# A change to a kernel

A Trainium2 kernel in Tile. Each change is traced through the code before it is run; then its result is given, and at the end why.

## The inputs

From the reference program:

~~~python
kernel_name = 'mk_decoder_preln_d1_seqx_r8_3b52e6'
~~~

The reference program's inputs, by name, type and shape:

~~~text
x: float32 [16, 64, 256]
ctx_512: float32 [16, 64, 64]
L0_attn_wq_codes: float32 [256, 2048]
L0_attn_wq_scales: float32 [8, 2048]
L0_attn_bq: float32 [2048]
L0_attn_wk_codes: float32 [256, 2048]
L0_attn_wk_scales: float32 [8, 2048]
L0_attn_bk: float32 [2048]
L0_attn_wv_codes: float32 [256, 2048]
L0_attn_wv_scales: float32 [8, 2048]
L0_attn_bv: float32 [2048]
L0_attn_wo_codes: float32 [2048, 256]
L0_attn_wo_scales: float32 [64, 256]
L0_attn_bo: float32 [256]
L0_xattn_Wq: float32 [2048, 256]
L0_xattn_w_kc_q: float32 [16, 128, 192]
L0_xattn_w_kc_kv: float32 [16, 128, 64]
L0_xattn_W_qr: float32 [16, 192, 64]
L0_xattn_W_kr: float32 [16, 64, 64]
L0_xattn_Wo: float32 [256, 2048]
L0_ffn_Wg: float32 [16, 256]
L0_ffn_W1: float32 [16, 176, 256]
L0_ffn_W3: float32 [16, 176, 256]
L0_ffn_W2: float32 [16, 256, 176]
L0_ffn_Ws1: float32 [352, 256]
L0_ffn_Ws3: float32 [352, 256]
L0_ffn_Ws2: float32 [256, 352]
~~~

## The kernel

This version passes the check below. Parts that the changes do not touch are left out, as marked.

~~~python
from contextlib import ExitStack, contextmanager
import concourse.bass as bass
import concourse.tile as tile
from concourse import mybir
from concourse.masks import make_identity
from concourse._compat import with_exitstack
F32 = mybir.dt.float32
F32R = mybir.dt.float32r
U32 = mybir.dt.uint32
I32 = mybir.dt.int32
AF = mybir.ActivationFunctionType
ALU = mybir.AluOpType
AX = mybir.AxisListType
B, S, D = 16, 64, 256
NT = B * S
NI = NT // 128
NH, HD = 16, 128
GH = 2
NG = NH // GH
DC, DCQ, R = 64, 192, 64
HQ = DCQ // 2
NQ = NH // 4
E, INTER, NGRP, TOPK, TOPKG = 16, 176, 4, 4, 2
SLOTS = 384
SHI = 2 * INTER
EPS = 1e-5
W_UP = 2 * 3 * 128
W_COLS = W_UP + 2 * D
ROW = D + E
BIG = 1e38
FAR = 65536.0
PIECES = (
# ... lines 33 to 40 left out
BLOCK_HEADS = ((0, 1), (1, 2), (2, 3))
EARLY = {7: 1, 8: 1, 9: 1, 10: 1, 11: 1, 12: 1, 14: 1, 15: 2, 16: 2, 17: 1, 18: 2}
RAW = {"wq": 1024, "wkq": 768, "wqr": 768, "wkr": 256, "wkv": 256, "wot": 1024}
@with_exitstack
def decoder_layer(ctx: ExitStack, tc: tile.TileContext, a: dict, out: bass.AP):
    nc = tc.nc
    PSUM = bass.MemoryType.PSUM
    const = ctx.enter_context(tc.tile_pool(name="const", bufs=1))
    acts = ctx.enter_context(tc.tile_pool(name="acts", bufs=1))
    small = ctx.enter_context(tc.tile_pool(name="small", bufs=3))
    dram = ctx.enter_context(tc.tile_pool(name="dram", bufs=1, space=bass.MemoryType.DRAM))
    ps_mm = ctx.enter_context(tc.tile_pool(name="ps_mm", bufs=4, space=PSUM))
    ps_at = ctx.enter_context(tc.tile_pool(name="ps_at", bufs=2, space=PSUM))
    ps_av = ctx.enter_context(tc.tile_pool(name="ps_av", bufs=2, space=PSUM))
    xw = ctx.enter_context(tc.tile_pool(name="xw", bufs=2))
    def mm_tile(rows=128, cols=512):
        return ps_mm.tile([128, 512], F32, tag="mm", name="mm")[:rows, :cols]
    def at_tile(shape):
        return ps_at.tile(shape, F32, tag="at", name="at")
    def av_tile():
        return ps_av.tile([128, 512], F32, tag="av", name="av")
    @contextmanager
    def after(*instructions):
        with ExitStack() as order:
            for ins in instructions:
                order.enter_context(tc.issue_after(ins))
            yield
    def matmuls(ps, pairs):
        for n, (l, r) in enumerate(pairs):
            m = nc.tensor.matmul(ps, lhsT=l, rhs=r, start=(n == 0), stop=(n == len(pairs) - 1))
        return m.ins
    def three(left, right):
        return [(left[0], right[0]), (left[0], right[1]), (left[1], right[0])]
    def parts_of(src, hi, lo, eng=None):
        nc.scalar.copy(hi, src)
        return (eng or nc.vector).tensor_tensor(lo, src, hi, ALU.subtract).ins
    x_pairs = [acts.tile([128, 2, D], F32, tag=f"x{n}", name=f"x{n}") for n in range(NI // 2)]
    x = [t[:, i, :] for t in x_pairs for i in range(2)]
    for i in range(4):
        (nc.scalar if i % 2 else nc.sync).dma_start(
            out=x[i], in_=a["x"][i * 128 : (i + 1) * 128, :]
        )
# ... lines 83 to 87 left out
    ident = const.tile([128, 128], F32, tag="ident", name="ident")
    make_identity(nc, ident)
    idle = av_tile()
    def turn_idly(times):
        for n in range(times):
            nc.tensor.transpose(idle[:, n % 4 * 128 : n % 4 * 128 + 128], ident, ident)
    turn_idly(22)
    half_power = const.tile([128, 4], F32, tag="half_power", name="half_power")
    nc.gpsimd.memset(half_power, -0.5)
    bqkv = const.tile([128, 3, NH], F32, tag="bqkv", name="bqkv")
    bo = const.tile([128, D], F32, tag="bo", name="bo")
    rope_q = const.tile([128, 3, 4, S], F32, tag="rope_q", name="rope_q")
    rope_k = const.tile([128, 2, DC], F32, tag="rope_k", name="rope_k")
    pts = [const.tile([128, 8, 2, S], F32, tag=f"pt{n}", name=f"pt{n}") for n in range(3)]
    zeros = const.tile([128, D], F32, tag="zeros", name="zeros")
    for t in (*pts, zeros):
        nc.gpsimd.memset(t, 0.0)
    n_pt, pn_turned = [0], []
    def load_constants():
        nc.sync.dma_start(out=bo, in_=a["bo"].partition_broadcast(128))
        nc.sync.dma_start(out=rope_q, in_=a["rope_q"])
        nc.sync.dma_start(out=rope_k, in_=a["rope_k"])
    variances, rstds, shifts, highs, lows = [], [], [], [], []
    norms, scaled, turned, silus, exps, softened = [], [], [], [], [], []
    def layernorm_t(which, halves=(0, 1), rows=None, meanwhile=None):
        xn_t = []
        order = ExitStack()
        for half in halves:
            mv = small.tile([128, 4, 2], F32, tag="ln_mv", name="ln_mv")
            for k in range(4):
                st = small.tile([128, 6], F32, tag="ln_st", name="ln_st")
# ... lines 119 to 122 left out
            var = small.tile([128, 4], F32, tag="ln_var", name="ln_var")
# ... lines 124 to 126 left out
            rstd = small.tile([128, 4], F32, tag="ln_rstd", name="ln_rstd")
            rstds.append(nc.gpsimd.tensor_tensor(rstd, var, half_power, ALU.pow).ins)
            shift = small.tile([128, 4], F32, tag="ln_shift", name="ln_shift")
# ... lines 130 to 138 left out
            for k in range(4):
                t = rows[k] if rows else small.tile([128, D], F32, tag="ln_x", name="ln_x", bufs=4)
# ... lines 141 to 155 left out
            parts = [
                acts.tile([128, 2, 512], F32R, tag=f"xn{half}{n}", name=f"xn{half}{n}_{which}")
# ... lines 158 to 183 left out
    xd = dram.tile([TOPK * NT + (E - 1) * SLOTS, ROW], F32, tag="xd", name="xd")
    yd = dram.tile([(E - 1) * SLOTS + TOPK * NT, D], F32, tag="yd", name="yd")
    def side_by_side(sent, others):
        for other in others:
            tc.declare_no_dep(sent, other, reason="each writes rows of its own")
        others.append(sent)
    def behind(read, writes):
        for w in writes:
            tc.add_manual_dep(
                read,
                w.name,
                mybir.DependencyInfo(mybir.DependencyClass.Sync, mybir.DependencyReason.DATA),
                reason="it reads rows of each",
            )
    def clear_slots(part, parts):
        n_in, n_out = (E - 1) * SLOTS, TOPK * NT
        for rows, first, n, p in ((xd, n_out, n_in, 80), (yd, n_in, n_out, 128)):
# ... lines 201 to 210 left out
        )
    def weight_parts(src, t, w, down_lo):
        nc.sync.dma_start(out=t, in_=src)
        nc.scalar.copy(w[0], t)
        for eng, cols in (
            (nc.vector, slice(0, W_UP)),
            (down_lo, slice(W_UP, W_COLS)),
        ):
            eng.tensor_tensor(w[1][:, cols], t[:, cols], w[0][:, cols], ALU.subtract)
        return w
    def expert_up(w, xs, n):
        ps = [mm_tile(cols=n) for _ in range(3)]
        return ps, [expert_up_part(k, w, xs, t) for k, t in enumerate(ps)][-1]
    def expert_up_part(k, w, xs, ps):
        pairs = []
        for c in range(2):
            cols = slice((c * 3 + k) * 128, (c * 3 + k + 1) * 128)
            pairs += three([p[:, cols] for p in w], [p[:, c, :] for p in xs])
        return matmuls(ps, pairs)
# ... lines 230 to 242 left out
    with ExitStack() as attn:
        soft = attn.enter_context(tc.tile_pool(name="soft", bufs=3))
        raw = attn.enter_context(tc.tile_pool(name="raw", bufs=1))
        xc = attn.enter_context(tc.tile_pool(name="xc", bufs=1))
        def softmax(sc, scale, eng=None):
            shape = [128, 8, S]
            m = small.tile([128, 8], F32, tag="sm_m", name="sm_m")
            nc.vector.tensor_reduce(m, sc, AX.X, ALU.max)
            p = soft.tile(shape, F32, tag="p", name="p")
            s = small.tile([128, 8], F32, tag="sm_s", name="sm_s")
# ... lines 253 to 264 left out
            pn = soft.tile(shape, F32, tag="pn", name="pn")
# ... lines 266 to 270 left out
            return pn
        def transposed(pn):
            ps = at_tile([128, 8, S])
            for n in range(4):
                last = nc.tensor.transpose(
                    ps[:, 2 * n : 2 * n + 2, :].rearrange("p a q -> p (a q)"),
                    pn[:, 2 * n : 2 * n + 2, :].rearrange("p a k -> p (a k)"),
                    ident,
                )
            pn_turned[:] = [last.ins]
            pt = pts[n_pt[0] % len(pts)]
            n_pt[0] += 1
            nc.scalar.copy(pt[:S, :, 0, :], ps[:S])
            pn_turned.append(nc.scalar.copy(pt[S:, :, 1, :], ps[S:]).ins)
            return pt
        kv = xc.tile([128, NI, DC], F32, tag="kv", name="kv")
        kv_bd = xc.tile([128, B, 2, S], F32, tag="kv_bd", name="kv_bd")
        def raw_tile(tag, shape):
            n = shape[1] * shape[2]
            t = raw.tile([128, RAW[tag]], F32, tag=tag, name=tag)
            return t[: shape[0], :n].rearrange("p (a b) -> p a b", a=shape[1])
# ... lines 292 to 299 left out
            def table(k, cols):
                return rope_k[:, k : k + 1, cols].broadcast_to([128, NI, cols.stop - cols.start])
# ... lines 302 to 324 left out
        def quad_steps(qd, weights, pool):
# ... lines 326 to 340 left out
            w_s = pool.tile([128, 3, 2, 2, DC], F32, tag="w_s", name="w_s")
            nc.gpsimd.memset(w_s, 0.0)
            yield
            w_q = [
                pool.tile([128, 2, 2, 4 * HQ], F32R, tag=f"w_q{n}", name=f"w_q{n}")
# ... lines 346 to 385 left out
            w_o = [pool.tile([128, 2, D], F32R, tag=f"w_o{n}", name=f"w_o{n}") for n in range(2)]
# ... lines 387 to 399 left out
        weights, quad_loads = {}, []
        def early_steps():
            yield from context_steps()
            yield from quad_steps(0, weights, xw)
            yield from quad_steps(1, weights, xw)
        early = early_steps()
        with tc.tile_pool(name="sw", bufs=2, side="right") as sw, tc.tile_pool(name="sa", bufs=2, side="right") as sa:
            loads, upto_head, loaded, mults, adds = [], [], {}, {}, []
            def load_weights(gr, names):
                for n in names:
                    k = "qkvo".index(n)
                    code = sw.tile([128, 2, 256], F32, tag="code", name="code", bufs=3)
                    scale = sw.tile([128, 2, 256], F32, tag="scale", name="scale", bufs=3)
                    nc.sync.dma_start(out=code, in_=a["codes"][gr, :, k])
                    load = nc.sync.dma_start(
                        out=scale,
                        in_=a["scales"][gr, :, k].unsqueeze(1).broadcast_to([16, 8, 2, 256]),
                    )
                    loads.append(load.ins)
                    loaded.setdefault(gr, {})[n] = code, scale
            def multiply(gr, names, *order):
                for n in names:
                    w = sw.tile([128, 2, 256], F32R, tag=f"w{n}", name=f"w{n}")
                    eng = nc.vector if n in "qk" or n == "v" and gr == 0 else nc.gpsimd
                    with after(*order):
                        mults[n] = eng.tensor_tensor(w, *loaded[gr].pop(n), ALU.mult).ins
                    ws.setdefault(gr, {})[n] = w
            ws = {}
            def values_of(w):
                v = sa.tile([128, NI, GH * HD], F32, tag="v", name="v")
# ... lines 430 to 442 left out
            def head_qk(w, h, begun=None):
                qk = begun or [sa.tile([128, NT], F32, tag=f"{n}T", name=f"{n}T") for n in "qk"]
                if begun:
                    with after(head_qk_part(w, h, qk, 1, 0, xn_t[0])):
                        for which in range(2):
                            head_qk_part(w, h, qk, which, 1, xn_t[1])
                    return qk
                for which in range(2):
                    for half in range(2):
                        head_qk_part(w, h, qk, which, half, xn_t[half])
                return qk
# ... lines 454 to 487 left out
            def head_values(v, pt, h):
                k0 = (h % GH) * HD
                o = [sa.tile([128, NT], F32R, tag=f"o{n}", name=f"o{n}", bufs=4) for n in range(2)]
# ... lines 491 to 508 left out
            def project(w, os, tiles=range(NI)):
                for i in tiles:
                    ps = mm_tile(cols=D)
                    cols = slice(i * 128, (i + 1) * 128)
                    matmuls(
                        ps,
                        [(os[k][n][:, cols], w["o"][:, k, :]) for k in range(GH) for n in range(2)],
                    )
                    nc.vector.tensor_tensor(x[i], ps, x[i], ALU.add)
            vs, qks, pns, os, drawn, put_off = {}, {}, {}, {}, {}, []
            begun = []
            def first_queries(xn_h):
                with after(turned[-1]):
                    turn_idly(14)
                load_weights(0, "qk")
                multiply(0, "q", variances[1])
                multiply(0, "k", scaled[3], lows[1])
                nc.sync.dma_start(out=bqkv, in_=a["bqkv"])
                load_weights(0, "v")
                begun.extend(sa.tile([128, NT], F32, tag=f"{n}T", name=f"{n}T") for n in "qk")
                return head_qk_part(ws[0], 0, begun, 0, 0, xn_h)
# ... lines 530 to 581 left out
        fs = ctx.enter_context(
            tc.tile_pool(name="fs", bufs=1, side="right", reuse_waits="tile")
        )
        normed = [None, None]
        upto = fs.tile([128, 128], F32, tag="upto", name="upto")
        ones = fs.tile([128, 128], F32, tag="ones", name="ones")
        first_slot = fs.tile([128, 4, E], F32, tag="first_slot", name="first_slot")
        carry = fs.tile([128, 4 * E], F32, tag="carry", name="carry")
        spill = fs.tile([128, TOPK, NI], F32, tag="spill", name="spill")
        wg_p = fs.tile([128, 2, 2, E], F32R, tag="wg_p", name="wg_p")
        ws2_p = [fs.tile([128, 3, D], F32R, tag=f"ws2{n}", name=f"ws2{n}") for n in range(2)]
        ws13_p = []
        logits = [fs.tile([128, 4, E], F32, tag=f"lg{h}", name=f"lg{h}") for h in range(2)]
        over = [fs.tile([128, 4, E], F32, tag=f"over{h}", name=f"over{h}") for h in range(2)]
        selected = [fs.tile([128, 4, E], F32, tag=f"sel{h}", name=f"sel{h}") for h in range(2)]
        places = [fs.tile([128, 4, E], F32, tag=f"nth{h}", name=f"nth{h}") for h in range(2)]
        slots = [fs.tile([128, TOPK, 4], F32, tag=f"slot{h}", name=f"slot{h}") for h in range(2)]
        row_of = fs.tile([128, NI], F32, tag="row_of", name="row_of")
        targets = [fs.tile([128, TOPK, 4], U32, tag=f"to{h}", name=f"to{h}") for h in range(2)]
        before = fs.tile([128, NI + 1, E], F32, tag="before", name="before")
        def load_shared(raw_of):
# ... lines 603 to 615 left out
            for n in range(2):
                t = xw.tile([128, 2, 2, 4 * HQ], F32R, tag=f"w_q{n}", name=f"ws13{n}")
# ... lines 618 to 627 left out
        def token_rows(half):
            return [rows[half][k // 2][:, k % 2, :D] for k in range(4)]
        rows = [None, None]
        sent_rows, sent_for = [], [[] for _ in range(TOPK)]
        def best(vals, n, sel):
            m = sel.shape[2]
            top = fs.tile([128, 4, 8], F32, tag="top", name="top")
            left = fs.tile(list(vals.shape), F32, tag=f"left{m}", name=f"left{m}")
            for k in range(4):
                nc.vector.max(top[:, k, :], vals[:, k, :])
            nc.vector.memset(top[:, :, n:], -3 * BIG)
            for k in range(4):
                nc.vector.match_replace(left[:, k, :], top[:, k, :], vals[:, k, :], 3 * BIG)
            nc.vector.tensor_tensor(sel, left[:, :, :m], vals[:, :, :m], ALU.not_equal)
        def choices(nth, sel):
            ch = fs.tile([128, TOPK, 4, E], F32, tag="ch", name="ch")
            for k in range(TOPK):
                nc.vector.scalar_tensor_tensor(
                    ch[:, k], nth, k + 1.0, sel, ALU.is_equal, ALU.mult
                )
            return ch
        def choose(half):
# ... lines 650 to 665 left out
            groups = fs.tile([128, 4, NGRP + 6], F32, tag="groups", name="groups", bufs=2)
            nc.vector.memset(groups, -3 * BIG)
            nc.vector.tensor_reduce(groups[:, :, :NGRP], by_group, AX.X, ALU.max)
            limit = fs.tile([128, 4, NGRP], F32, tag="limit", name="limit")
            best(groups, TOPKG, limit)
            nc.vector.tensor_scalar(limit, limit, 2 * BIG, -BIG, ALU.mult, ALU.add)
            cand = fs.tile([128, 4, E + 4], F32, tag="cand", name="cand", bufs=2)
# ... lines 673 to 691 left out
            back = fs.tile([128, 4], F32, tag="back", name="back")
# ... lines 693 to 713 left out
            slot = fs.tile([128, 4, E], F32, tag="slot", name="slot")
# ... lines 715 to 718 left out
            of = fs.tile([128, TOPK, 4, E], F32, tag="of", name="of")
# ... lines 720 to 726 left out
        def send(half, choices=range(TOPK), waits=()):
            to = targets[half]
            for k in choices:
                for i in range(4):
                    sent = nc.gpsimd.indirect_dma_start(
                        out=xd[: TOPK * NT + (E - 1 - k) * SLOTS],
                        out_offset=bass.IndirectOffsetOnAxis(ap=to[:, k, i : i + 1], axis=0),
                        in_=rows[half][i // 2][:, i % 2, :],
                        in_offset=None,
                    ).ins
                    side_by_side(sent, sent_rows)
                    sent_for[k].append(sent)
                    behind(sent, waits)
        def slots_are_short():
            ps = av_tile()[:, :E]
            nc.tensor.matmul(ps, lhsT=ones, rhs=before[:, NI, :], start=True, stop=True)
            most = fs.tile([128, 1], F32, tag="most", name="most")
            nc.vector.tensor_reduce(most, ps[:, : E - 1], AX.X, ALU.max)
            short = fs.tile([128, 1], I32, tag="short", name="short")
            nc.vector.tensor_scalar(short, most, SLOTS + 0.5, None, ALU.is_gt)
            return nc.values_load(short[:1], min_val=0, max_val=1)
        def weights_without_slot(half, p):
            w = over[half]
            nc.vector.tensor_tensor(w, w, selected[half], ALU.mult)
            nc.vector.tensor_tensor(w, w, p, ALU.mult)
            return w
        def weights_of_choices(half):
            shape = [128, 4, E]
            lg = logits[half]
            m = fs.tile([128, 4], F32, tag="r_m", name="r_m")
            nc.vector.tensor_reduce(m, lg, AX.X, ALU.max)
            p = fs.tile(shape, F32, tag=f"r_p{half}", name=f"r_p{half}")
            nc.vector.tensor_tensor(p, lg, m.unsqueeze(2).broadcast_to(shape), ALU.subtract)
            exps.append(nc.scalar.activation(p, p, AF.Exp).ins)
            s = fs.tile([128, 4], F32, tag="r_s", name="r_s")
            nc.vector.tensor_reduce(s, p, AX.X, ALU.add)
            nc.vector.reciprocal(s, s)
            nc.vector.tensor_tensor(p, p, s.unsqueeze(2).broadcast_to(shape), ALU.mult)
            sel = selected[half]
            last = fs.tile([128, 4], F32, tag=f"cl{half}", name=f"cl{half}")
            nc.vector.tensor_tensor(last, sel[:, :, E - 1], p[:, :, E - 1], ALU.mult)
            nth = fs.tile(shape, F32, tag="slot", name="nth_back")
            nc.vector.tensor_tensor(
                nth, places[half], sel[:, :, E - 1 :].broadcast_to(shape), ALU.add
            )
            ch = choices(nth, sel)
            kept = fs.tile(shape, F32, tag="slot", name="kept")
            nc.vector.scalar_tensor_tensor(kept, over[half], 0.5, p, ALU.is_lt, ALU.mult)
            nc.vector.tensor_tensor(
                ch, ch, kept.unsqueeze(1).broadcast_to([128, TOPK, 4, E]), ALU.mult
            )
            w = fs.tile([128, TOPK, 4], F32, tag=f"cw{half}", name=f"cw{half}")
            nc.vector.tensor_reduce(w, ch, AX.X, ALU.add)
            return w, last, p
        def shared_up(half, k, pool):
            n = min(128, SHI - k * 128)
            cols = slice(k * 128, k * 128 + n)
            ps = []
            for w in range(2):
                t = mm_tile(rows=n)
                pairs = []
                for c in range(2):
                    pairs += three(
                        [p[:, w, c, cols] for p in ws13_p], [p[:, c, :] for p in normed[half]]
                    )
                matmuls(t, pairs)
                ps.append(t)
            g = pool.tile([128, 512], F32, tag=f"rt{k % 2}0", name="sg")[:n]
            silus.append(nc.scalar.activation(g, ps[0], AF.Silu).ins)
            if half == 0:
                return g, ps[1]
            h = pool.tile([128, 512], F32, tag=f"rt{k % 2}1", name="sh")[:n]
            nc.scalar.copy(h, ps[1])
            return g, h
        def shared_hidden(k, g, up, pool, h_p=None):
            n = min(128, SHI - k * 128)
            h = pool.tile([128, 512], F32, tag=f"rt{k % 2}0", name="sgh")[:n]
            nc.vector.tensor_tensor(h, up, g, ALU.mult)
            h_p = [
                t[:n]
                for t in h_p
                or [
                    pool.tile([128, 512], F32R, tag=f"c_t{m}", name=f"sh{m}", bufs=4)
                    for m in range(2)
                ]
            ]
            lows.append(parts_of(h, h_p[0], h_p[1]))
            return h_p
        def shared_output(half, hs):
            for k in range(4):
                ps = mm_tile(cols=D)
                cols = slice(k * 128, (k + 1) * 128)
                pairs = []
                for t, h_p in enumerate(hs):
                    n = min(128, SHI - t * 128)
                    pairs += three([p[:, cols] for p in h_p], [w[:n, t, :] for w in ws2_p])
                matmuls(ps, pairs)
                i = half * 4 + k
                nc.vector.tensor_tensor(x[i], ps, x[i], ALU.add)
        def add_last(half, k, ps):
            i = half * 4 + k
            nc.vector.scalar_tensor_tensor(
                x[i], ps, routed[half][1][:, k : k + 1], x[i], ALU.mult, ALU.add
            )
        routed = []
        with (
            tc.tile_pool(name="xb", bufs=1, reuse_waits="tile") as xb,
            tc.tile_pool(name="xa", bufs=2, reuse_waits="tile") as xa,
        ):
            def rope_table(t, k):
                return rope_q[:, t, k : k + 1, :].broadcast_to([128, 8, S])
            def rotated_queries(w_q, half, roped):
                for t in range(3):
                    m = []
                    for ab in range(2):
                        ps = mm_tile()
                        cols = slice(t * 128, (t + 1) * 128)
                        pairs = []
                        for c in range(2):
                            pairs += three(
                                [w[:, c, ab, cols] for w in w_q],
                                [p[:, c, :] for p in xn_t[half]],
                            )
                        asked = matmuls(ps, pairs)
                        ps3 = ps.rearrange("p (b s) -> p b s", s=S)
                        for k in range(2):
                            mt = xa.tile(
                                [128, 8, S], F32, tag=f"rt{ab}{k}", name=f"rt{ab}{k}"
                            )
                            factors = nc.vector.tensor_tensor(
                                mt, ps3, rope_table(t, 2 * ab + k), ALU.mult
                            )
                            m.append(mt)
                    for ab, (one, two, op) in enumerate(
                        ((m[0], m[3], ALU.subtract), (m[2], m[1], ALU.add))
                    ):
                        r = xa.tile([128, 512], F32, tag=f"roped{t}{ab}", name=f"roped{t}{ab}", bufs=1)
                        nc.gpsimd.tensor_tensor(
                            r.rearrange("p (b s) -> p b s", s=S), one, two, op
                        )
                        roped.append(r)
                    roped_last[0] = factors.ins
                    yield asked
            def pair_queries(w_s, roped, roped_done=()):
                ps, products = [mm_tile() for _ in range(2)], []
                left = [4 if h in (1, 2) else 2 for h in range(4)]
                first = [True] * 4
                for t in range(3):
                    for ab in range(2):
                        for blk in range(2):
                            h = BLOCK_HEADS[t][blk]
                            left[h] -= 1
                            products.append(
                                nc.tensor.matmul(
                                    ps[h // 2][(h % 2) * 64 : (h % 2) * 64 + 64],
                                    lhsT=w_s[:, t, blk, ab, :],
                                    rhs=roped[2 * t + ab],
                                    start=first[h],
                                    stop=left[h] == 0,
                                ).ins
                            )
                            first[h] = False
                behind(products[0], roped_done)
                q_rs = []
                for pr in range(2):
                    q_r = xa.tile([128, 512], F32, tag="q_r", name="q_r", bufs=2)
                    nc.scalar.copy(q_r, ps[pr])
                    q_rs.append(q_r)
                return q_rs, products[-1]
            def pair_scores(q_r, half, eng):
                sc = at_tile([128, 8, S])
                sc4 = sc.rearrange("p (h g) s -> p h g s", h=2)
                for g in range(2):
                    for pp in range(2):
                        for par in range(2):
                            b = 4 * g + 2 * par + pp
                            last = nc.tensor.matmul(
                                sc4[par * 64 : par * 64 + 64, :, 2 * g + pp, :],
                                lhsT=q_r[:, b * S : (b + 1) * S],
                                rhs=kv_bd[:, half * 8 + b],
                                start=True,
                                stop=True,
                            )
                return softmax(sc, None, eng), last.ins
            def pair_context(pt, half):
                av = av_tile()
                for k in range(4):
                    for hp in range(2):
                        last = nc.tensor.matmul(
                            av[hp * 64 : hp * 64 + 64, k * 128 : (k + 1) * 128],
                            lhsT=kv[:, half * 4 + k, :],
                            rhs=pt[:, 4 * hp + k].rearrange("p a q -> p (a q)"),
                            start=True,
                            stop=True,
                        )
                c_t = [
                    xa.tile([128, 512], F32R, tag=f"c_t{n}", name=f"c_t{n}", bufs=4)
                    for n in range(2)
                ]
                parts_of(av, c_t[0], c_t[1])
                return c_t, last.ins
            def cross_project(w_o, c_ts, half, last):
                for k in range(4):
                    ps = (av_tile()[:, :D] if last else mm_tile(cols=D))
                    cols = slice(k * 128, (k + 1) * 128)
                    pairs = []
                    for pr in range(2):
                        pairs += three(
                            [c[:, cols] for c in c_ts[pr]], [w[:, pr, :] for w in w_o]
                        )
                    m = matmuls(ps, pairs)
                    i = half * 4 + k
                    nc.vector.tensor_tensor(x[i], ps, x[i], ALU.add)
                return m
            def dense_weights():
                parts = [
                    xw.tile([128, 2, 2, 4 * HQ], F32R, tag=f"w_q{n}", name=f"w_last{n}")
                    .rearrange("p a b c -> p (a b c)")[:, :W_COLS]
                    for n in range(2)
                ]
                up = xb.tile([128, 3, 2, 2, DC], F32, tag="w_s", name="w_last_up")
                down = xb.tile([128, 2, D], F32, tag="w_o0", name="w_last_down")
                for t, cols in (
                    (up.rearrange("p a b c d -> p (a b c d)"), slice(0, W_UP)),
                    (down.rearrange("p a b -> p (a b)"), slice(W_UP, W_COLS)),
                ):
                    nc.sync.dma_start(out=t, in_=a["W123"][E - 1][:, cols])
                    parts_of(t, parts[0][:, cols], parts[1][:, cols])
                return parts
            def dense_up(half, *order):
                ps = []
                for k in range(3):
                    ps.append(mm_tile())
                    with after(order[k]):
                        expert_up_part(k, w_last, normed[half], ps[k])
                g, up, g2, up2 = (
                    xa.tile([128, 512], F32, tag=f"roped{t}", name=f"dense{t}", bufs=1)
                    for t in ("00", "01", "20", "21")
                )
                silus.append(nc.scalar.activation(g, ps[0], AF.Silu).ins)
                nc.scalar.copy(up, ps[1])
                silus.append(nc.scalar.activation(g2[64:], ps[2][:64], AF.Silu).ins)
                nc.scalar.copy(up2[64:], ps[2][64:])
                return g, up, g2, up2
            def dense_gated(g, up, g2, up2):
                h_p = [
                    xa.tile([128, 512], F32R, tag=f"roped1{n}", name=f"dense1{n}", bufs=1)
                    for n in range(2)
                ]
                h_p.append(xa.tile([128, 512], F32R, tag="q_r", name="dense2"))
                nc.vector.tensor_tensor(g, up, g, ALU.mult)
                parts_of(g, h_p[0], h_p[1])
                nc.vector.tensor_tensor(g2[:64], up2[64:], g2[64:], ALU.mult)
                parts_of(g2[:64], h_p[2][:64], h_p[2][64:])
                return h_p
            def dense_out(h_p, half, tiles, add):
                for k in tiles:
                    ps = av_tile()[:, :D]
                    expert_output(ps, w_last, h_p, slice(k * 128, k * 128 + 128))
                    add(half, k, ps)
            xn_t = xn_t2
            units = [(0, 0), (1, 0), (0, 1), (2, 0), (3, 0), (1, 1), (2, 1), (3, 1)]
            late = {1: quad_steps(2, weights, xb), 3: quad_steps(3, weights, xw)}
            prep = iter(())
            roped, pns = {}, {}
            roped_last, projected = [None], None
            for n in range(len(units) + 2):
                here = range(len(units))
                if n in late:
                    prep = late[n]
                    next(prep)
                roped[n] = []
                qd, half = units[min(n, len(units) - 1)]
                rotate = iter(rotated_queries(weights[qd][0], half, roped[n]) if n in here else ())
                with after(*([projected] if n < len(units) and projected else [])):
                    pts_n = [transposed(pn) for pn in pns.pop(n - 2, ())]
                if n < len(units):
                    roped_done = list(roped_last)
                    order = [m for m in [next(rotate, None)] if m]
                    if n - 1 in here:
                        with after(*order, *([pn_turned[0]] if n > 2 else [])):
                            q_rs, product = pair_queries(
                                weights[units[n - 1][0]][1], roped.pop(n - 1), roped_done
                            )
                        order = [product]
                    c_ts = []
                    for pt in pts_n:
                        with after(*order):
                            c_t, product = pair_context(pt, units[n - 2][1])
                        order = [product]
                        c_ts.append(c_t)
                    if n == 0:
                        with tc.issue_after(highs[-1]), tc.issue_after(lows[-1]):
                            xn_t += layernorm_t(2, (1,))
                    else:
                        pns[n - 1] = []
                        for q_r in q_rs:
                            with after(*order):
                                pn, product = pair_scores(q_r, units[n - 1][1], nc.gpsimd)
                            order = [product]
                            pns[n - 1].append(pn)
                    if n in late:
                        with after(*order):
                            next(prep)
                    with after(*order):
                        next(rotate)
                    if n in late:
                        next(prep)
                else:
                    if n - 1 in here:
                        q_rs, _ = pair_queries(weights[units[n - 1][0]][1], roped.pop(n - 1))
                    c_ts = [pair_context(pt, units[n - 2][1])[0] for pt in pts_n]
                    if n - 1 in here:
                        pns[n - 1] = [pair_scores(q_rs[0], units[n - 1][1], nc.vector)[0]]
                    if n - 1 in here:
                        pns[n - 1].append(pair_scores(q_rs[1], units[n - 1][1], nc.vector)[0])
                if n - 2 in here:
                    projected = cross_project(
                        weights[units[n - 2][0]][2], c_ts, units[n - 2][1], n - 1 == len(units)
                    )
                for _ in rotate:
                    pass
                if n == 3:
                    next(prep)
                else:
                    for _ in prep:
                        pass
                if n < 4:
                    with after(quad_loads[(1, 2, 2, 3)[n]]):
                        for part in range(2):
                            clear_slots(2 * n + part, 8)
                if n == 5:
                    load_shared(
                        lambda k: raw_tile(*(
                            ("wq", [128, 2, SHI]),
                            ("wkq", [128, 2, SHI]),
                            ("wqr", [128, 2, D]),
                            ("wot", [128, 2, D]),
# ... lines 1065 to 1067 left out
                if n == 6:
                    rows[0] = [raw_tile(tag, [128, 2, ROW]) for tag in ("wq", "wkq")]
                    normed[0] = layernorm_t(3, (0,), token_rows(0))[0]
                if n == 7:
                    choose(0)
                    send(0, (0, 1))
                if n == 8:
                    w_last = dense_weights()
                    with after(exps[-1]):
                        routed.append(weights_of_choices(0))
                if n == 9:
                    rows[1] = [
                        xw.tile([128, 3, 2, 2, DC], F32, tag="w_s", name="rows1")
# ... lines 1081 to 1083 left out
                    ]
                    normed[1] = layernorm_t(3, (1,), token_rows(1))[0]
                    high = highs[-1]
                    scored, placed, aimed = choose(1)
                    sh = [
                        xb.tile([128, 2, 2, 4 * HQ], F32R, tag=f"w_q{m}", name=f"sh{m}")
# ... lines 1090 to 1093 left out
                    for k in range(3):
                        with after(*pn_turned[(0 if k else 1) :]):
                            up = shared_up(0, k, xa)
                            part = [t[:, k * 512 : (k + 1) * 512] for t in sh]
                            hs.append(shared_hidden(k, *up, xa, part))
                    with tc.issue_after(rstds[-1]):
                        send(0, (2,), [lows[-1]])
                    with after(projected, scaled[-1]):
                        shared_output(0, hs)
                    send(0, (3,), [high])
                    send(1)
                    with after(high):
                        dense_ups = dense_up(0, turned[-1], scored, scored)
                    with after(aimed, scored):
                        ups = [shared_up(1, 0, xa)]
                    with after(aimed, placed):
                        ups.append(shared_up(1, 1, xa))
                        hs = [shared_hidden(k, *ups[k], xa) for k in range(2)]
                        ups.append(shared_up(1, 2, xa))
                        hs.append(shared_hidden(2, *ups[2], xa))
                        h_p = dense_gated(*dense_ups)
                        shared_output(1, hs)
                        dense_out(h_p, 0, range(4), add_last)
    fw = ctx.enter_context(tc.tile_pool(name="fw", bufs=2, reuse_waits="tile"))
    fx = ctx.enter_context(tc.tile_pool(name="fx", bufs=2, reuse_waits="tile"))
    fh = ctx.enter_context(tc.tile_pool(name="fh", bufs=2, reuse_waits="tile"))
    fy = ctx.enter_context(tc.tile_pool(name="fy", bufs=2, reuse_waits="tile"))
    gated, up_done = [None], [None]
    def expert_weights(src, down_lo=nc.gpsimd):
        return weight_parts(
            src,
            fw.tile([128, W_COLS], F32, tag="w123", name="w123"),
            [
                fw.tile([128, W_COLS], F32R, tag=f"w123{n}", name=f"w123{n}", bufs=3)
                for n in range(2)
            ],
            down_lo,
        )
    def expert_inputs(e):
        t = fx.tile([128, SLOTS // 128, ROW], F32, tag="xr", name="xr", bufs=3)
# ... lines 1134 to 1139 left out
        to = fx.tile([128, SLOTS // 128], U32, tag="to", name="to", bufs=8)
        parts = [fx.tile([128, 2, SLOTS], F32R, tag=f"xs{n}", name=f"xs{n}") for n in range(2)]
# ... lines 1142 to 1151 left out
    def expert_hidden(w, xs, n):
        ps, up_done[0] = expert_up(w, xs, n)
        g, h, g2, h2 = (
            fh.tile([128, SLOTS], F32, tag=tag, name=tag)[:, :n] for tag in ("g", "h", "g2", "h2")
        )
        h_p = [
            fh.tile([128, SLOTS], F32R, tag=tag, name=tag)[:, :n] for tag in ("hp0", "hp1", "hp2")
# ... lines 1159 to 1166 left out
    def send_outputs(e, w, h_p, to):
        last = []
        y = fy.tile([128, SLOTS // 128, D], F32, tag="y", name="y")
        ps = [av_tile() for _ in range(2)]
# ... lines 1171 to 1188 left out
    def load_outputs(k):
        tiles = []
        for n in range(NI // 2):
            t = fy.tile([128, 2, D], F32, tag="got", name="got", bufs=9)
            first = (E - 1) * SLOTS + (TOPK - 1 - k) * NT + n * 256
            got = nc.sync.dma_start(
                out=t, in_=yd[first : first + 256].rearrange("(p i) d -> p i d", p=128)
            ).ins
            behind(got, returned)
            tiles.append(t)
        return tiles
    def add_outputs(k, got, cw):
        for i in range(NI):
            y, w = got[i // 2][:, i % 2], cw[i // 4][:, k, i % 4 : i % 4 + 1]
            if i % 3 == 2:
                nc.scalar.activation(y, y, AF.Copy, scale=w)
                nc.gpsimd.tensor_tensor(x[i], x[i], y, ALU.add)
            else:
                nc.vector.scalar_tensor_tensor(x[i], y, w, x[i], ALU.mult, ALU.add)
    def dense_hidden(w, half, n):
        return expert_hidden(w, [p[:, :, n * 256 : n * 256 + 256] for p in normed[half]], 256)
    def dense_output(w, h_p, half, n, add):
        for b in range(2):
            ps = av_tile()[:, :D]
            expert_output(ps, w, h_p, slice(b * 128, b * 128 + 128))
            add(half, 2 * n + b, ps)
    def dense_expert(w, half, add):
        for n in range(2):
            dense_output(w, dense_hidden(w, half, n), half, n, add)
# ... lines 1218 to 1248 left out
        for ins in (*last, gated[0]):
# ... lines 1250 to 1261 left out
    def add_over(half, k, ps):
        i = half * 4 + k
        nc.vector.scalar_tensor_tensor(
            x[i], ps, w_over[half][:, k, :1], x[i], ALU.mult, ALU.add
        )
    with tc.If(short > 0):
        w_over = [weights_without_slot(half, routed[half][2]) for half in range(2)]
        with tc.For_i(0, E - 1, 1) as e:
            w = expert_weights(a["W123"][bass.ds(e, 1)].rearrange("o p c -> p (o c)"))
            for half in range(2):
                dense_expert(w, half, add_over)
                t = fs.tile([128, 4, E], F32, tag="slot", name="w_next")
# ... lines 1274 to 1277 left out
def _rope(length, dim):
    import numpy as np
    inv = np.float32(1.0) / np.float32(10000.0) ** (
        np.arange(0, dim, 2, dtype=np.float32) / np.float32(dim)
    )
    f = np.arange(length, dtype=np.float32)[:, None] * inv[None, :].astype(np.float32)
    return (np.repeat(g(f).astype(np.float32), 2, axis=-1) for g in (np.sin, np.cos))
# ... lines 1285 to 1288 left out
    up = out[:, :, : W_UP].reshape(E, 128, 2, 3, 128)
# ... lines 1290 to 1299 left out
def kernel(**inputs):
# ... lines 1301 to 1304 left out
    sa, xa, ff = "L0_attn_", "L0_xattn_", "L0_ffn_"
    arrays = {"x": v["x"].reshape(NT, D), "ctx": v["ctx_512"].reshape(NT, DC)}
    for part, rows in (("codes", 128), ("scales", 4)):
# ... lines 1308 to 1318 left out
    def quads(w):
        return w.reshape(NQ, NH // NQ, HD, -1).transpose(0, 2, 1, 3)
# ... lines 1321 to 1337 left out
    arrays["rope_k"] = np.tile(np.stack([cos, sin], axis=1), (2, 1, 1))
# ... lines 1339 to 1341 left out
    arrays["first_slot"] = np.tile(np.append(first, -FAR), 4).astype(np.float32)
    arrays["carry"] = np.tile(np.arange(E) > 0, 4).astype(np.float32)
    pairs = np.arange(NT).reshape(NI // 2, 128, 2).transpose(1, 0, 2).reshape(128, NI)
    arrays["row_of"] = ((E - 1) * SLOTS + TOPK * NT + pairs).astype(np.float32)
    arrays["empty"] = np.tile(
# ... lines 1347 to 1353 left out
    for name, arr in arrays.items():
        arr = np.ascontiguousarray(arr)
        feed[f"in_{name}"] = arr
        aps[name] = nc.dram_tensor(
            f"in_{name}", arr.shape, mybir.dt.from_np(arr.dtype), kind="ExternalInput"
        ).ap()
    out = nc.dram_tensor("out_0", (NT, D), F32, kind="ExternalOutput").ap()
# ... lines 1361 to 1365 left out
~~~

## The check

Each version is built for the chip and then run in the instruction-level simulator with its race detector on. The run must end, and the outputs must be finite and agree with the reference within bounds. A version can fail by a data race, a semaphore race, a deadlock, NaN or inf, wrong values, a read of memory that it has not written, or a refusal by the build. The simulator fills memory that was never written with NaN and refuses most reads of bytes that still belong to an earlier tile. Tile gives a tile its slot at its first write; tiles of one tag take their slots in the order in which the code first writes them, while other ready work may be reordered; a deadlock over slots is found when the kernel is built.

## Change 1, to the kernel above

~~~diff
--- before.py
+++ after.py
@@ -72,8 +72,9 @@
     def three(left, right):
         return [(left[0], right[0]), (left[0], right[1]), (left[1], right[0])]
     def parts_of(src, hi, lo, eng=None):
-        nc.scalar.copy(hi, src)
+        high_last[0] = nc.scalar.copy(hi, src).ins
         return (eng or nc.vector).tensor_tensor(lo, src, hi, ALU.subtract).ins
+    high_last = [None]
     x_pairs = [acts.tile([128, 2, D], F32, tag=f"x{n}", name=f"x{n}") for n in range(NI // 2)]
     x = [t[:, i, :] for t in x_pairs for i in range(2)]
     for i in range(4):
@@ -778,19 +779,17 @@
             w = fs.tile([128, TOPK, 4], F32, tag=f"cw{half}", name=f"cw{half}")
             nc.vector.tensor_reduce(w, ch, AX.X, ALU.add)
             return w, last, p
-        def shared_up(half, k, pool):
+        def shared_products(half, k, w):
             n = min(128, SHI - k * 128)
             cols = slice(k * 128, k * 128 + n)
-            ps = []
-            for w in range(2):
-                t = mm_tile(rows=n)
-                pairs = []
-                for c in range(2):
-                    pairs += three(
-                        [p[:, w, c, cols] for p in ws13_p], [p[:, c, :] for p in normed[half]]
-                    )
-                matmuls(t, pairs)
-                ps.append(t)
+            t = mm_tile(rows=n)
+            pairs = []
+            for c in range(2):
+                pairs += three([p[:, w, c, cols] for p in ws13_p], [p[:, c, :] for p in normed[half]])
+            return t, matmuls(t, pairs)
+        def shared_up(half, k, pool, ps=None):
+            n = min(128, SHI - k * 128)
+            ps = ps or [shared_products(half, k, w)[0] for w in range(2)]
             g = pool.tile([128, 512], F32, tag=f"rt{k % 2}0", name="sg")[:n]
             silus.append(nc.scalar.activation(g, ps[0], AF.Silu).ins)
             if half == 0:
@@ -951,8 +950,9 @@
                     (down.rearrange("p a b -> p (a b)"), slice(W_UP, W_COLS)),
                 ):
                     nc.sync.dma_start(out=t, in_=a["W123"][E - 1][:, cols])
-                    parts_of(t, parts[0][:, cols], parts[1][:, cols])
-                return parts
+                    if t is up:
+                        parts_of(t, parts[0][:, cols], parts[1][:, cols])
+                return parts, lambda: parts_of(t, parts[0][:, cols], parts[1][:, cols])
             def dense_up(half, *order):
                 ps = []
                 for k in range(3):
@@ -998,52 +998,73 @@
                 roped[n] = []
                 qd, half = units[min(n, len(units) - 1)]
                 rotate = iter(rotated_queries(weights[qd][0], half, roped[n]) if n in here else ())
-                with after(*([projected] if n < len(units) and projected else [])):
-                    pts_n = [transposed(pn) for pn in pns.pop(n - 2, ())]
-                if n < len(units):
-                    roped_done = list(roped_last)
-                    order = [m for m in [next(rotate, None)] if m]
-                    if n - 1 in here:
-                        with after(*order, *([pn_turned[0]] if n > 2 else [])):
-                            q_rs, product = pair_queries(
-                                weights[units[n - 1][0]][1], roped.pop(n - 1), roped_done
-                            )
+                if n == len(units) + 1:
+                    half, ups, c_ts, order = units[-1][1], [], [], []
+                    for pn in pns.pop(n - 2):
+                        with after(*order):
+                            pt = transposed(pn)
+                        with after(pn_turned[0]):
+                            ps, product = shared_products(0, 0, len(ups))
+                        ups.append(ps)
+                        with after(product):
+                            c_t, product = pair_context(pt, half)
+                        c_ts.append(c_t)
                         order = [product]
-                    c_ts = []
-                    for pt in pts_n:
+                    c_high = high_last[0]
+                    with after(product):
+                        ps, product = shared_products(0, 1, 0)
+                    ups.append(ps)
+                    with after(product):
+                        projected = cross_project(weights[units[-1][0]][2], c_ts, half, True)
+                    with after(c_high):
+                        rest_of_last()
+                else:
+                    with after(*([projected] if n < len(units) and projected else [])):
+                        pts_n = [transposed(pn) for pn in pns.pop(n - 2, ())]
+                    if n < len(units):
+                        roped_done = list(roped_last)
+                        order = [m for m in [next(rotate, None)] if m]
+                        if n - 1 in here:
+                            with after(*order, *([pn_turned[0]] if n > 2 else [])):
+                                q_rs, product = pair_queries(
+                                    weights[units[n - 1][0]][1], roped.pop(n - 1), roped_done
+                                )
+                            order = [product]
+                        c_ts = []
+                        for pt in pts_n:
+                            with after(*order):
+                                c_t, product = pair_context(pt, units[n - 2][1])
+                            order = [product]
+                            c_ts.append(c_t)
+                        if n == 0:
+                            with tc.issue_after(highs[-1]), tc.issue_after(lows[-1]):
+                                xn_t += layernorm_t(2, (1,))
+                        else:
+                            pns[n - 1] = []
+                            for q_r in q_rs:
+                                with after(*order):
+                                    pn, product = pair_scores(q_r, units[n - 1][1], nc.gpsimd)
+                                order = [product]
+                                pns[n - 1].append(pn)
+                        if n in late:
+                            with after(*order):
+                                next(prep)
                         with after(*order):
-                            c_t, product = pair_context(pt, units[n - 2][1])
-                        order = [product]
-                        c_ts.append(c_t)
-                    if n == 0:
-                        with tc.issue_after(highs[-1]), tc.issue_after(lows[-1]):
-                            xn_t += layernorm_t(2, (1,))
+                            next(rotate)
+                        if n in late:
+                            next(prep)
                     else:
-                        pns[n - 1] = []
-                        for q_r in q_rs:
-                            with after(*order):
-                                pn, product = pair_scores(q_r, units[n - 1][1], nc.gpsimd)
-                            order = [product]
-                            pns[n - 1].append(pn)
-                    if n in late:
-                        with after(*order):
-                            next(prep)
-                    with after(*order):
-                        next(rotate)
-                    if n in late:
-                        next(prep)
-                else:
-                    if n - 1 in here:
-                        q_rs, _ = pair_queries(weights[units[n - 1][0]][1], roped.pop(n - 1))
-                    c_ts = [pair_context(pt, units[n - 2][1])[0] for pt in pts_n]
-                    if n - 1 in here:
-                        pns[n - 1] = [pair_scores(q_rs[0], units[n - 1][1], nc.vector)[0]]
-                    if n - 1 in here:
-                        pns[n - 1].append(pair_scores(q_rs[1], units[n - 1][1], nc.vector)[0])
-                if n - 2 in here:
-                    projected = cross_project(
-                        weights[units[n - 2][0]][2], c_ts, units[n - 2][1], n - 1 == len(units)
-                    )
+                        if n - 1 in here:
+                            q_rs, _ = pair_queries(weights[units[n - 1][0]][1], roped.pop(n - 1))
+                        c_ts = [pair_context(pt, units[n - 2][1])[0] for pt in pts_n]
+                        if n - 1 in here:
+                            pns[n - 1] = [pair_scores(q_rs[0], units[n - 1][1], nc.vector)[0]]
+                        if n - 1 in here:
+                            pns[n - 1].append(pair_scores(q_rs[1], units[n - 1][1], nc.vector)[0])
+                    if n - 2 in here:
+                        projected = cross_project(
+                            weights[units[n - 2][0]][2], c_ts, units[n - 2][1], n - 1 == len(units)
+                        )
                 for _ in rotate:
                     pass
                 if n == 3:
@@ -1072,7 +1093,7 @@
                     choose(0)
                     send(0, (0, 1))
                 if n == 8:
-                    w_last = dense_weights()
+                    w_last, rest_of_last = dense_weights()
                     with after(exps[-1]):
                         routed.append(weights_of_choices(0))
                 if n == 9:
@@ -1092,8 +1113,11 @@
                     ]
                     hs = []
                     for k in range(3):
-                        with after(*pn_turned[(0 if k else 1) :]):
-                            up = shared_up(0, k, xa)
+                        while len(ups) < 2 * k + 2:
+                            with after(projected):
+                                ups.append(shared_products(0, k, len(ups) % 2)[0])
+                        with after(c_high):
+                            up = shared_up(0, k, xa, ups[2 * k : 2 * k + 2])
                             part = [t[:, k * 512 : (k + 1) * 512] for t in sh]
                             hs.append(shared_hidden(k, *up, xa, part))
                     with tc.issue_after(rstds[-1]):
~~~

### Trace

1. The hunks in order.
   - `parts_of` stores its ScalarE copy in `high_last[0]`; `high_last = [None]` is bound just after.
   - `shared_up` is split: `shared_products(half, k, w)` makes one `mm` tile of PSUM, and `shared_up` takes an optional `ps`.
   - `dense_weights` converts one column range only `if t is up`, and returns `parts` plus a lambda for the other range.
   - Trip n == 9 of the unit loop gets its own branch: two transposes, three shared products, two contexts, `cross_project`, `rest_of_last()`. The other trips move into an `else`.
   - At n == 8, `w_last, rest_of_last` are unpacked.
   - At n == 9, the shared loop fills `ups` up to `2 * k + 2` and orders by `c_high` and `projected`.

2. `high_last`. The closure reads the name when called, and the first call comes after the binding line, since `parts_of` is only defined above it. `.ins` is already used on the results of `nc.scalar.copy`. Closed.

3. `shared_products`. `matmuls` returns `m.ins`, so the function gives (tile, instruction). Each call takes a [n, 512] F32 tile, which is 2048 bytes per partition, one bank. The pairs are unchanged: for c in 0, 1, three pairs each, six matmuls, the first with `start`. For k = 2, n = min(128, 352 − 256) = 96, so rows 0 to 95. For half 1, `ps` is None and the list comprehension makes both tiles as before. Closed.

4. Trip n == 9, first part. `units` has 8 entries, so n runs 0 to 9 and len(units) + 1 = 9. `pns.pop(7)` was filled at n == 8 with two entries.
   - Trip one: transpose; `shared_products(0, 0, 0)` gives ups[0]; the context follows.
   - Trip two: transpose after the first context; `shared_products(0, 0, 1)` gives ups[1]; the context follows.
   - Then `shared_products(0, 1, 0)` gives ups[2].
   - `normed[0]` was set at n == 6 and `ws13_p` is filled from the trip n == 5 onward in lines partly left out; both come before n == 9 in the code. `half` is 1 for unit (3, 1), which is what the context and the projection need. `c_high` is the high copy of the second context.

5. Do the `mm` slots deadlock? There are 4. Three are held by ups[0..2]; later `mm` tiles of `layernorm_t` or `choose`, whose bodies are partly left out, may come between ups[2] and ups[3]. ups[0] and ups[1] are freed by the Silu and the VectorE multiply of k = 0. These depend on `c_high`, `xa` tiles and the `sh` tiles, none of which needs the second half's layernorm by any printed line. Only ups[2] has its partner, ups[3], still to come; its own slot is freed by the Silu of k = 1, which reads ups[2] alone. That leaves at least three slots moving, so no cycle is shown.

6. The shared loop. k = 0: len(ups) = 3, and 3 < 2 is false. k = 1: 3 < 4, so one product with w = 3 % 2 = 1. k = 2: 4 < 6 gives w = 0, then w = 1. The slices `ups[0:2]`, `ups[2:4]`, `ups[4:6]` pair gate with up. Correct. The later `ups = [shared_up(1, 0, xa)]` rebinds the name after the last use. Closed.

7. Order edges. `issue_after` adds edges only from traced instructions on the engine of the named one. `projected` and `product` are TensorE, `c_high` is ScalarE. Each named instruction is traced earlier, so no edge points forward. The edges carry no data dependence; the tiles do that.

8. `dense_weights`. The loop reads `for t, cols in ((up.rearrange("p a b c d -> p (a b c d)"), slice(0, W_UP)), (down.rearrange("p a b -> p (a b)"), slice(W_UP, W_COLS)))`. Does `if t is up` hold on the first trip? `up` is the tile of shape [128, 3, 2, 2, 64]. `t` is the result of `up.rearrange(...)`, of shape [128, 768], a different Python object. `is` compares identity, so the test is False. On the second trip `t` is a view of `down`, and the test is False again. Hence no `parts_of` runs inside the loop.

9. What the lambda covers. It closes over `t` and `cols` with their final values: the `down` view and slice(768, 1280). `rest_of_last()` at n == 9 therefore writes parts[0][:, 768:1280] and parts[1][:, 768:1280], and nothing else. Columns 0 to 767 of both `w_last` tiles have no writer: the `up` DMA lands in the staging tile `w_last_up`, and nothing copies it on.

10. Who reads columns 0 to 767? `dense_up(0, turned[-1], scored, scored)` calls `expert_up_part(k, w_last, normed[half], ps[k])`. With c = 0, k = 0 the columns are 0:128; with c = 1, k = 2 they are (3 + 2) · 128 = 640:768. So the 18 matmuls of the three calls have `lhsT` wholly inside the unwritten range. `dense_up` is called unconditionally at n == 9. No other printed line writes this range under `w_last`.

11. What do the bytes hold? The tiles come from `xw`, tags `w_q0` and `w_q1`, bufs 2, whose slots earlier served the quads' query weights. The slot is given at the first write, now the copy in `rest_of_last`. The up range in that slot has never been written by the new tile; the bytes still belong to the earlier quad tile. The check refuses such a read. Even if finite old data were accepted, the dense expert would use the wrong weights.

12. Other places. The read of `down` at n == 9 follows its DMA through the tile dependence, and `dense_out` reads columns 768 on after the write in `rest_of_last`. The PSUM use has no new overlap: `cross_project` with `last` True uses `av` tiles, and the Trainium skill's bank rule is met, since two live tiles never share a bank. The `else` branch for n ≤ 8 keeps its old calls in order.

13. Forecast. The one fault found is certain on every schedule: the up columns of `w_last` are never written and are read by `dense_up`. It should show as a refused read of unwritten or earlier-tile bytes. Wrong values is the less likely form, should the stale bytes be let through; a complaint at build time is a smaller possibility.

Verdict before the run: it reads memory that it has not written, or goes out of bounds (chance of passing: 3 in 100).

### Result

The version read memory that it had not written, or went out of bounds.

~~~text
RuntimeError: Attempt to read data for sbuf tensor w_last0_4732 (id: 662) accessed memory that's potentially conflicting with
  - w_q0_3402 (line 346, id: 473)
~~~

## Trying a fix

Step 8 found it: `t is up` compares the rearranged view with its tile and is never true. The tile `w_last0_4732` thus still overlaps `w_q0_3402` of line 346 in its unwritten columns. The repair must select the up range by `cols`, keeping the down range deferred.

~~~diff
--- before.py
+++ after.py
@@ -951,5 +951,5 @@
                 ):
                     nc.sync.dma_start(out=t, in_=a["W123"][E - 1][:, cols])
-                    if t is up:
+                    if cols.start == 0:
                         parts_of(t, parts[0][:, cols], parts[1][:, cols])
                 return parts, lambda: parts_of(t, parts[0][:, cols], parts[1][:, cols])
~~~

The first pass has `slice(0, W_UP)`, so it converts columns 0 to 767 at n == 8; the lambda keeps the last `t` and `cols` and converts 768 to 1279 at n == 9. Every column read from `w_last` then has a writer. The remaining risk is a slot deadlock among the four `mm` tiles, three of them held early, or an ordering cycle through left-out lines. Step 5 shows no such cycle, so a pass is likely. Chance of passing: 86 in 100.

The patched version passed the check.

The run confirms that writing the up columns inside `dense_weights` clears the refusal (simulator only; not run on a chip). The patch cures the fault: both column ranges of `w_last` now have a writer. It adds no order and gives up nothing of the change, since the down range stays deferred to `rest_of_last()`. The feared slot deadlock among the `mm` tiles did not appear. No other printed line shows the same identity test. Selecting by `cols` is one repair and not the only one: any test that is true on the up trip alone would do.

## Why change 1 failed

The deciding rule is that most reads of bytes that still belong to an earlier tile are refused, here the `lhsT` reads of the matmuls in `dense_up`; it comes from the stated check. Before the change, `parts_of` ran unconditionally on both trips of the loop, so both column ranges were written before `dense_up` read them.

On a chip the failing code itself gives wrong weights: old contents of the slot would enter the dense expert (not run).

The trace in hindsight. The forecast was right. Step 8 decided it, with 9 to 11 following the unwritten 768 columns to their reader and the earlier quad tile. The 18 matmuls recount: three calls of six.

Step 11's "The slot is given at the first write, now the copy in `rest_of_last`" is true of `w_last0` in the failing version; `w_last1` is first written by the VectorE subtraction of the same call. In the patched version both tiles are first written in the up range.

Step 5 leaned on the partly left-out `layernorm_t` and `choose`. The patched version keeps the same `mm` order and passed, so the slot doubt is settled for this build, and the `ups` pairing and the order edges held in the simulator. Step 8 rested on `rearrange` giving a new object; the message and the pass fit that.

To carry over. When a loop body becomes conditional and the rest moves to a closure, evaluate the condition on each trip with the object actually bound, here a rearranged view compared by `is`, and check that the two parts together write every column later read.
